# A change to a kernel

A Trainium2 kernel in raw Bass. Each change is traced through the code before it is run; then its result is given, and at the end why.

## The kernel

This version passes the check below. Parts that the changes do not touch are left out, as marked.

~~~python
from contextlib import ExitStack
import concourse.bass as bass
from concourse import mybir
F32 = mybir.dt.float32
F16 = mybir.dt.float16
BF16 = mybir.dt.bfloat16
I32 = mybir.dt.int32
ALU = mybir.AluOpType
ACT = mybir.ActivationFunctionType
AX_X = mybir.AxisListType.X
ds = bass.ds
P = 128
BANK = 512
EXPONENT_BITS = 0x7F800000
HALF_TOP = 14
def attention_pair_kernel(nc, x, wf, bf, wg, bg, wh, bh, gamma0, wq, bq, wk, bk, wv, bv, gamma1, out):
    B, H, W, C = x.shape
    N = H * W
    CK = wf.shape[1]
    T = N // P
    C1 = C + 1
    CH = 2 * BANK
    NCH = N // CH
    BPC = CH // P
    KS = 4 * CK
    KM = KS + 2
    HIGH = 2 * KS
    KX = HIGH + KS + 1
    UP = 12
    MAX_UP = 15
    GFW = 2 * CK
    PW = GFW + C
    PAIRS = BPC // 2
    RT = T // BPC
    ATN = N // BANK
    ATS = T * ATN
    U0 = 8
# ... lines 38 to 51 stand in the diff
    SQ = CH // SUMS
    GROUP = 4
    ADDS = T // GROUP * (GROUP - 1) - 1
    TILES = BPC * ATN
    UNITS = 2 * NCH
# ... lines 57 to 63 left out
    with ExitStack() as ctx:
        def sb(name, shape, dt):
            return ctx.enter_context(nc.sbuf_tensor(name, shape, dt))
        def sem(name):
            return ctx.enter_context(nc.semaphore(name))
        score_banks = ctx.enter_context(nc.psum_tensor("score_banks", [P, 4, BANK], F32))
        sum_banks = ctx.enter_context(nc.psum_tensor("sum_banks", [P, 4, BANK], F32))
# ... lines 71 to 75 left out
        b0 = sb("b0", [P, PW], F32)
# ... lines 77 to 96 left out
        ident = sb("ident", [P, P], F32)
        ident_h = sb("ident_h", [P, P], F16)
        ones_h = sb("ones_h", [P, 1], F16)
        ones_w = sb("ones_w", [P, P // SUMS], F32)
        credit = sb("credit", [P, 14], F32)
        proj = sb("proj", [P, 2, T, PW], F32)
        fg_high = sb("fg_high", [P, T, 2, CK], F16)
        fg_low = sb("fg_low", [P, T, 2, CK], F16)
# ... lines 105 to 111 left out
        g_stack = sb("g_stack", [P, T, P], F16)
        f_stack = sb("f_stack", [P, T, P], F16)
        c_stack = sb("c_stack", [P, 2, BPC, KM], F16)
        g_tr = sb("g_tr", [P, 2, N], F16)
# ... lines 116 to 125 stand in the diff
        k_high = sb("k_high", [P, N], F16)
        k_low = sb("k_low", [P, N], F16)
        v1 = sb("v1", [P, T, C], F32)
# ... lines 129 to 143 left out
        w_in, x_loaded, y_stored = sem("w_in"), sem("x_loaded"), sem("y_stored")
        ident_zero, stack_zero, ident_f, ident_ready, const_ready = sem("ident_zero"), sem("stack_zero"), sem("ident_f"), sem("ident_ready"), sem("const_ready")
        w_ready = sem("w_ready")
        xt_ps, xt_dve = sem("xt_ps"), sem("xt_dve")
        pj_ps, pj_act = sem("pj_ps"), sem("pj_act")
        high_ready, low_ready, g_stacked, f_stacked = sem("high_ready"), sem("low_ready"), sem("g_stacked"), sem("f_stacked")
        pool_go = sem("pool_go")
# ... lines 151 to 156 stand in the diff
        x_abs_ready, bound_ps, w1s_ready = sem("x_abs_ready"), sem("bound_ps"), sem("w1s_ready")
        coef_ps, coef_sb = sem("coef_ps"), sem("coef_sb")
        v1_ps, v1_sb, v1_biased, h_biased = sem("v1_ps"), sem("v1_sb"), sem("v1_biased"), sem("h_biased")
        qk_ps, high_done, low_done = sem("qk_ps"), sem("high_done"), sem("low_done")
        k_copied = [sem(f"k_copied_{j}") for j in range(NCH)]
        s_ready, bias_ready, exp1_done, pv1_done = sem("s_ready"), sem("bias_ready"), sem("exp1_done"), sem("pv1_done")
        row_ready, chunk_w_ready = sem("row_ready"), sem("chunk_w_ready")
# ... lines 164 to 169 stand in the diff
        o_dve, o_ps = sem("o_dve"), sem("o_ps")
        block = ctx.enter_context(nc.Block())
        N_W = 25
# ... lines 173 to 178 left out
        pair_a, pair_b = score_banks[:, 0:2, :], score_banks[:, 2:4, :]
        pair_c, pair_d = sum_banks[:, 2:4, :], sum_banks[:, 0:2, :]
# ... lines 181 to 190 left out
        def _(sp):
            def load(image):
                sp.dma_start(x_in[:, :, :], x_t[image]).then_inc(x_loaded, 16)
# ... lines 194 to 208 left out
            sp.dma_start(b1v[:, :], bv.partition_broadcast(P)).then_inc(w_in, 16)
            sp.dma_start(hb_raw[:, :], bh.unsqueeze(1)).then_inc(w_in, 16)
            sp.dma_start(gammas[:, 0:1], gamma0.partition_broadcast(P)).then_inc(w_in, 16)
            sp.dma_start(gammas[:, 1:2], gamma1.partition_broadcast(P)).then_inc(w_in, 16)
            sp.wait_ge(xt_ps, RT)
            load(1 % B)
            sp.wait_ge(xt_ps, 2 * RT)
            load(2 % B)
            with sp.Fori(0, B) as image:
# ... lines 218 to 229 stand in the diff
            sp.wait_ge(y_stored, 16 * (NCH * B + FREE))
        @block.gpsimd
        def _(pool):
            nc.gpsimd.memset(ident[:], 0.0).then_inc(ident_zero, 1)
# ... lines 234 to 237 left out
            nc.gpsimd.tensor_copy(ident_h[:], ident[:]).then_inc(ident_ready, 1)
            nc.gpsimd.memset(g_stack[:], 0.0).then_inc(const_ready, 1)
            nc.gpsimd.memset(f_stack[:], 0.0).then_inc(stack_zero, 1)
            nc.gpsimd.memset(c_stack[:], 0.0).then_inc(const_ready, 1)
            pool.wait_ge(stack_zero, 1)
            nc.gpsimd.memset(f_stack[:, :, KS:KM], 2.0 ** MAX_UP).then_inc(const_ready, 1)
            nc.gpsimd.memset(ones_w[:], 1.0).then_inc(const_ready, 1)
            nc.gpsimd.memset(ones_h[:], 1.0).then_inc(const_ready, 1)
            nc.gpsimd.memset(credit[:, 0:1], 0.0).then_inc(exp0_done, FREE_ST)
            nc.gpsimd.memset(credit[:, 1:2], 0.0).then_inc(a_used, FREE_A)
            nc.gpsimd.memset(credit[:, 2:3], 0.0).then_inc(pv0_done, FREE_E0)
# ... lines 249 to 287 stand in the diff
                if i == 0:
                    return
                pool.wait_ge(exp0_done, step + 1 + FREE_ST)
                if i == 1:
                    pool.wait_ge(pv0_done, (image * NCH + max(q - 1, 0)) * T + FREE_E0)
                    nc.gpsimd.tensor_tensor(acc, e_whole[:, 0, :], e_whole[:, 1, :], ALU.add).then_inc(e_added, 1)
                    return
# ... lines 295 to 312 stand in the diff
                for k in range(PAIRS):
                    t = r * BPC + 2 * k
                    mm = nc.tensor.transpose(bank[:, k * P:(k + 1) * P],
                                             x_in[:, t:t + 2, :].rearrange("p a c -> p (a c)"), ident[:, :])
                mm.then_inc(xt_ps, 1)
            def project0(par, r, pair):
                for k in range(PAIRS):
                    cols = slice((r * PAIRS + k) * P, (r * PAIRS + k + 1) * P)
                    for a in range(2):
                        rows = slice(a * C, (a + 1) * C)
                        mm = nc.tensor.matmul(pair[:, a, k * P:k * P + PW], x_tr[par][rows, cols], w0[rows, :],
                                              start=True, stop=True)
                mm.then_inc(pj_ps, 1)
            def project_v(half, pair):
                for k in range(T // 4):
                    cols = slice((half * (T // 4) + k) * P, (half * (T // 4) + k + 1) * P)
                    for a in range(2):
                        rows = slice(a * C, (a + 1) * C)
                        mm = nc.tensor.matmul(pair[:, a, k * C:(k + 1) * C], mid_tr[rows, cols], w1v[rows, :],
                                              start=True, stop=True)
                mm.then_inc(v1_ps, 1)
            def project_qk(par, r, pair):
                for a in range(2):
                    rows = slice(a * C, (a + 1) * C)
                    mm = nc.tensor.matmul(pair[:, a, :], w1s[rows, par, :], mid_tr[rows, r * BANK:(r + 1) * BANK],
# ... lines 338 to 343 left out
            def turn_stack(n, bank):
                src = f_stack if n % 2 == 0 else g_stack
                out = bank.bitcast(F16)
                for k in range(BPC):
                    block_of = k if n % 2 == 0 else 2 * (k % PAIRS) + k // PAIRS
                    mm = nc.tensor.transpose(out[:, k * P:(k + 1) * P], src[:, (n // 2) * BPC + block_of, :], ident_h[:, :])
                mm.then_inc(unit_ps, 1)
            def max_pass_tiles(ahead, blk, js, banks=2):
                image, par, q = ahead
                for j in js:
                    pe.wait_ge(a_used, image * ATS + q * TILES + blk * ATN + j + 1 + FREE_A - banks)
                    nc.tensor.matmul(sum_banks[:, (2 + j % banks) % 4, :],
                                     g_tr[HIGH:KX, par, q * CH + blk * P:q * CH + (blk + 1) * P],
# ... lines 357 to 363 stand in the diff
                    mm = nc.tensor.matmul(score_banks[0:KM, half + k // 4, (k % 4) * P:(k % 4 + 1) * P],
                                          c_stack[:, (q + 1) % 2, k, :], ident_h[:, :], start=True, stop=True)
                mm.then_inc(mrow_ps, 1)
            def first_max_rows():
                pe.wait_ge(a_used, TILES + EARLY * ATN + FREE_A)
                pe.wait_ge(max_split, 1)
                for k in range(BPC):
                    mm = nc.tensor.matmul(score_banks[0:KM, k // 4, (k % 4) * P:(k % 4 + 1) * P],
                                          c_stack[:, 0, k, :], ident_h[:, :], start=True, stop=True)
                mm.then_inc(mrow_ps, 1)
            def scores0(image, par, q, i, ahead=None, blk=None, js=()):
                pe.wait_ge(exp0_done, image * NCH * T + q * T + i + 1)
                for h in range(2):
                    mm = nc.tensor.matmul(score_banks[:, 2 * (i % 2) + h, :], f_tr[0:KM, par, i * P:(i + 1) * P],
                                          g_tr[0:KM, par, q * CH + h * BANK:q * CH + (h + 1) * BANK],
                                          start=True, stop=True)
                    if h == 1:
                        mm.then_inc(st_ready, 1)
                    if js:
                        max_pass_tiles(ahead, blk, js[h:h + 1])
            def values0(image, par, q, i):
# ... lines 385 to 390 stand in the diff
                                          skip_group_check=True)
                if i == T - 1:
                    mm.then_inc(v0_full, 1)
                    return
                if on_pool(i):
                    mm.then_inc(pv0_done, 1)
# ... lines 397 to 399 left out
                sum_of(e_whole[:, i % U0, :], i == GROUP - 1, False).then_inc(pv0_done, 1)
            def last_sums0(image, q):
                sum_of(e_whole[:, (T - 1) % U0, :], False, False)
                pe.wait_ge(e_added, (image * NCH + q + 1) * ADDS)
                sum_of(e_sum[:, q % 2, :], False, True).then_inc(pv0_done, 1)
            def sum_of(terms, first, final):
                for c in range(SUMS):
                    rows = slice(c * (P // SUMS), (c + 1) * (P // SUMS))
# ... lines 408 to 420 stand in the diff
                return (image, par, q) if q < NCH else (image + 1, 1 - par, q - NCH)
# ... lines 422 to 435 stand in the diff
                    if i < LAST:
                        scores0(image, par, q, i, after(image, par, q + 1), EARLY + i // 4, tiles)
                    else:
                        scores0(image, par, q, i, after(image, par, q + 2), (i - LAST) // 4, tiles)
                    if i == MROW_AT:
                        max_rows(image, q)
                    if q == 0 or i > CATCH_AT:
                        if i >= LAG0:
                            values0(image, par, q, i - LAG0)
                    elif i < LAG0:
                        values0(image, par, q - 1, T - LAG0 + i)
                    elif i == LAG0:
# ... lines 448 to 453 stand in the diff
                            values0(image, par, q, i - LAG0)
            def scores1(image, i, k, u):
                pe.wait_ge(bias_ready, image * STEPS1 + k + 1)
                for h in range(2):
                    col = (u % NCH) * CH + h * BANK
                    bank = score_banks[:, 2 * (u % 2) + h, :]
                    for k_part in (k_high, k_low):
                        for c in range(2):
                            mm = nc.tensor.matmul(bank[c * C:(c + 1) * C, :], q_split[:, query_col(i) + c * C:query_col(i) + (c + 1) * C],
                                                  k_part[:, col:col + BANK], start=k_part is k_high, stop=k_part is k_low,
                                                  skip_group_check=True)
                mm.then_inc(s_ready, 1)
            def values1(image, t, u):
# ... lines 467 to 470 left out
                pe.wait_ge(exp1_done, image * STEPS1 + t * U1 + u + 1)
                for half in range(2):
                    mm = nc.tensor.matmul(sum_banks[half * C:(half + 1) * C, j, :],
                                          v_scaled[:, u // NCH, j, :], half_of_chunk(u, half),
# ... lines 475 to 481 stand in the diff
                                                 ident[:, :])
                    mm.then_inc(o_ps, 1)
# ... lines 484 to 529 left out
            pe.wait_ge(unit_sb, 2 * UNITS)
            first_max_rows()
            def image_steps(image, par):
                for q in range(NCH):
                    chunk0(image, par, q)
                ahead, last = image + 2, NCH - 1
                pe.wait_ge(a_used, ((image + 1) * NCH + 1) * TILES + EARLY * ATN + FREE_A)
                pe.wait_ge(w1s_ready, image + 1)
# ... lines 538 to 551 stand in the diff
                        pe.wait_ge(mid_ready, image * NCH + 4 + FREE)
                        project_qk(par, 3, pair_d)
# ... lines 554 to 556 left out
                    elif u == 2:
                        pe.wait_ge(x_loaded, 16 * (ahead + 1))
                        pe.wait_ge(low_done, 2 * (image * NCH + 4))
# ... lines 560 to 568 left out
                    elif u == 5:
                        pe.wait_ge(xt_dve, ahead * RT + 4)
                        project0(par, 1, pair_c)
                        pe.wait_ge(pj_act, ahead * RT + 1)
                        project0(par, 2, pair_d)
                    elif u == 6:
                        pe.wait_ge(pj_act, ahead * RT + 2)
# ... lines 576 to 586 stand in the diff
                            pe.wait_ge(pj_act, ahead * RT + 3)
                        if t == 1 and u == 1:
                            pe.wait_ge(pj_act, ahead * RT + 4)
                        if not first or u >= LAG1:
# ... lines 591 to 595 left out
                pe.wait_ge(f_stacked, (ahead + 1) * 4)
                pe.wait_ge(g_stacked, (ahead + 1) * 4)
                for n in range(4):
                    pe.wait_ge(bias_ready, (image + 1) * STEPS1 - (1 if n < 2 else 0) + FREE_S1)
                    turn_stack(n, score_banks[:, n, :])
                pe.wait_ge(unit_sb, ahead * UNITS + 1)
# ... lines 602 to 609 stand in the diff
            with pe.Fori(0, B // 2) as two:
                for par in range(2):
                    image_steps(two * 2 + par, par)
        @block.scalar
        def _(act):
            def max_rows(chunk, place, bank):
                act.wait_ge(mrow_ps, chunk + 1)
                nc.scalar.copy(g_cols[KS:KM, place * CH:(place + 1) * CH].rearrange("p (a n) -> p a n", a=2),
                               score_banks[KS:KM, bank:bank + 2, :]).then_inc(mrow_sb, 1)
            def copy_values0(image, q):
# ... lines 620 to 625 stand in the diff
                    if i == MROW_AT:
                        max_rows(image * NCH + q + 1, (par * NCH + q + 1) % (2 * NCH), 2 * ((i + 1) % 2))
                    act.wait_ge(st_ready, step + 1)
                    act.wait_ge(pv0_done, step + 1)
# ... lines 630 to 633 left out
                    nc.scalar.activation(e_whole[:, i % U0, :].rearrange("p (a n) -> p a n", a=2),
                                         score_banks[:, 2 * (i % 2):2 * (i % 2) + 2, :],
                                         ACT.Exp, bias=no_bias[:, 0:1], scale=down0[:, par:par + 1]
# ... lines 637 to 642 stand in the diff
                               pair_cols(pair)[:, :, :, 0:PW]).then_inc(pj_act, 1)
            def projected_v(image, half, pair):
                act.wait_ge(v1_ps, 2 * image + half + 1)
                nc.scalar.copy(v1[:, half * (T // 2):(half + 1) * (T // 2), :].rearrange("p (k a) c -> p a k c", a=2),
                               pair.rearrange("p a (k c) -> p a k c", c=C)).then_inc(v1_sb, 1)
# ... lines 648 to 653 left out
            def k_first(image, par, r, pair):
                high(image, par, r, pair, k_high, slice(C, P))
            def turned_unit(image, n, bank, par):
                act.wait_ge(unit_ps, image * UNITS + n + 1)
                dst = f_tr if n % 2 == 0 else g_tr
# ... lines 659 to 663 left out
            for image in range(2):
                for n in range(UNITS):
                    turned_unit(image, n, score_banks[:, n % 4, :], image)
            max_rows(0, 0, 0)
            def image_steps(image, par):
# ... lines 669 to 684 stand in the diff
                        act.wait_ge(bias_ready, step + 1 + FREE_S1)
                        nc.scalar.activation(e_whole[:, u, :], e_whole[:, u, :], ACT.Exp, bias=exp_bias[:, u:u + 1],
# ... lines 687 to 700 left out
                for n in range(4):
                    turned_unit(ahead, n, score_banks[:, n, :], par)
# ... lines 703 to 710 stand in the diff
                for par in range(2):
                    image_steps(two * 2 + par, par)
        @block.vector
        def _(dve):
            class Chain:
# ... lines 716 to 719 left out
                def link(self, ins):
                    self.count(ins)
                    self.wait()
                def wait(self):
                    dve.wait_ge(dve_step, self.base + self.n)
            chain = Chain()
            nc.vector.memset(bound_in[C:C1, :], 1.0).then_inc(const_ready, 1)
            def weights():
# ... lines 728 to 740 left out
                nc.vector.tensor_copy(mid_t[:, :], sum_banks[0:C, 0, 0:P]).then_inc(coef_sb, 1)
                dve.wait_ge(coef_ps, 2)
# ... lines 743 to 752 stand in the diff
                nc.vector.tensor_copy(x_tr[par][:, r * BANK:(r + 1) * BANK], bank).then_inc(xt_dve, 1)
            def scan_x(image, par):
                dve.wait_ge(xt_dve, (image + 1) * RT)
# ... lines 756 to 759 left out
                nc.vector.reduce_max(x_abs[:, :], x_abs2[:, :], AX_X).then_inc(x_abs_ready, 1)
            def scales(image, par, bank):
# ... lines 762 to 770 left out
                nc.vector.tensor_scalar(w1s[:, par, :], w1[:, :], up[:, 0:1], None, ALU.mult).then_inc(w1s_ready, 1)
            def block_max(chunk, blk, js, banks=2):
                for j in js:
                    dve.wait_ge(a_ready, chunk * TILES + blk * ATN + j + 1)
# ... lines 775 to 782 stand in the diff
                    tiles = range(2 * (i % 4), 2 * (i % 4) + 2)
                    if i < LAST:
# ... lines 785 to 803 stand in the diff
                cols = slice(q * BANK, (q + 1) * BANK)
                chain.link(nc.vector.tensor_tensor(sum_banks[:, 1, :], sum_banks[:, 1, :], v_sb[:, :], ALU.mult))
                nc.vector.tensor_tensor(mid_tr[:, cols], sum_banks[:, 1, :], x_tr[par][:, cols], ALU.add
                                        ).then_inc(mid_ready, 1)
            def rebase(value):
                chain.base, chain.n = value, 0
            def low(image, par, r, pair, dst, high_part, rows, out_rows, n):
                dve.wait_ge(high_done, 2 * (image * NCH + r) + n + 1)
                nc.vector.scalar_tensor_tensor(chunk_of(dst[out_rows, :], r), pair[rows, :, :],
# ... lines 813 to 821 stand in the diff
                dve.wait_ge(pj_act, (image + 1) * RT)
                chain.link(nc.vector.tensor_tensor(fg_of(par), fg_of(par), b0[:, 0:GFW].unsqueeze(1)
                                                   .to_broadcast([P, T, GFW]), ALU.add))
# ... lines 825 to 866 left out
            dve.wait_ge(f_stacked, 4)
            dve.wait_ge(g_stacked, 4)
            fg_scales(1)
            fg_scaled(1, 1)
            fg_high_part(1, 1)
# ... lines 872 to 878 stand in the diff
            def image_steps(image, par):
                start = image * PER_IMAGE + START
# ... lines 881 to 895 stand in the diff
                    chain.link(nc.vector.tensor_tensor_reduce(
                        out=part_scr[:, :], in0=part_sum[:, par, :], in1=chunk_w[:, par, :], scale=1.0, scalar=0.0,
                        op0=ALU.mult, op1=ALU.add, accum_out=row_sum1[:, par:par + 1]))
                    chain.link(nc.vector.reciprocal(inv_sum1[:, par:par + 1], row_sum1[:, par:par + 1]))
                    chain.count(nc.vector.tensor_scalar(norm_w[:, par, :], chunk_w[:, par, :], inv_sum1[:, par:par + 1],
                                                       None, ALU.mult))
                def weigh_values(i, par):
                    chain.wait()
# ... lines 904 to 909 left out
                def steps1(t, first, n=0):
                    for u in range(U1):
# ... lines 912 to 914 left out
                        dve.wait_ge(pv1_done, k + 1)
                        nc.vector.tensor_scalar(e_whole[:, u, :], score_banks[:, 2 * (u % 2):2 * (u % 2) + 2, :]
                                                .rearrange("p a n -> p (a n)"), neg_down[:, par:par + 1], None, ALU.mult, ALU.min,
                                                accum_out=exp_bias[:, u:u + 1]).then_inc(bias_ready, 1)
                        if j == NCH - 1:
                            dve.wait_ge(bias_ready, k + 1 + FREE_S1)
# ... lines 921 to 928 stand in the diff
                        if n == 1 and u == 0:
                            fg_bias(image + 2, par)
# ... lines 931 to 948 left out
                with dve.Fori(5, T // 2) as t:
                    rebase(start + L0 + LINK_PIECES + t * (2 * LINK_BLOCK) - LINK_W)
                    steps1(t, False)
                    assert chain.n == 2 * LINK_BLOCK
                rebase(start + PER_IMAGE - LINK_W - LINK_BOUND)
                scan_x(image + 2, par)
# ... lines 955 to 968 stand in the diff
                for par in range(2):
                    image_steps(two * 2 + par, par)
# ... lines 971 to 988 left out
~~~

## The check

Each version is built for the chip and then run in the instruction-level simulator with its race detector on. The run must end, and the outputs must be finite and agree with the reference within bounds. A version can fail by a data race, a semaphore race, a deadlock, NaN or inf, wrong values, a read of memory that it has not written, or a refusal by the build. The simulator fills memory that was never written with NaN and refuses most reads of bytes that still belong to an earlier tile. The race detector takes semaphore waits and drains, with what follows from them, as order. Queue order serves between TensorE's matmuls and transposes, except in the row-tile case below; on another engine it does not order a compute instruction's write after an earlier compute instruction's read, whatever the distance. It also counts as data races, when nothing orders them, two engines on one PSUM bank and 32-partition quadrant, reads included; two matmuls from different row tiles of one tiling mode into one bank and quadrant; and two Pool instructions in which different Q7 cores both read or both write the same 16 partitions, the cores being counted from each operand's start partition. A wait on an engine's compute instruction covers its earlier compute instructions. Most reads of SBUF or PSUM bytes last written under another tensor's name are refused, padding included.

## Change 1, to the kernel above

~~~diff
--- before.py
+++ after.py
@@ -38,14 +38,17 @@
     U1 = 2 * NCH
     LAG0 = 4
     LAG1 = 7
+    STACK_AT, H_PARTS = 7, 8
+    BACK = (2, 3, 0, 1)
     STEPS0, STEPS1 = NCH * T, T * NCH
     FREE_ST, FREE_A, FREE_E0, FREE_S1, FREE_E1 = 2, 4, U0, 2, U1
-    FREE = 1
+    FREE, FREE_Y = 1, 3
     EARLY = U0 // 4
     LAST = T - U0
     MROW_AT = LAST + 2
-    SPREAD_AT = 5
-    FINISH_AT = 6
+    PICK_AT = 5
+    SPREAD_AT = 6
+    FINISH_AT = 7
     CATCH_AT = 8
     DELAY = 1
     SUMS = 4
@@ -116,10 +119,11 @@
         f_tr = sb("f_tr", [P, 2, N], F16)
         tile_max = sb("tile_max", [P, BPC, ATN], F32)
         row_max0 = sb("row_max0", [P, BPC], F32)
-        max_rest = sb("max_rest", [P, BPC], F32)
+        c_whole = sb("c_whole", [P, BPC], F32)
         v_sb = sb("v_sb", [P, BANK], F32)
         e_sum = sb("e_sum", [P, 2, CH], F32)
-        inv_d = sb("inv_d", [P, SQ], F32)
+        d_sb = sb("d_sb", [P, SQ], F32)
+        inv_sum0 = sb("inv_sum0", [P, BPC], F32)
         e_whole = sb("e_whole", [P, U1, CH], F32)
         o_tr = sb("o_tr", [P, NCH, BANK], F32)
         q_split = sb("q_split", [P, N], F16)
@@ -151,6 +155,7 @@
         fg_abs_ready, fg_top_ready = sem("fg_abs_ready"), sem("fg_top_ready")
         unit_ps, unit_sb = sem("unit_ps"), sem("unit_sb")
         a_ready, a_used = sem("a_ready"), sem("a_used")
+        row_max_ready, c_high_ready = sem("row_max_ready"), sem("c_high_ready")
         max_split, mrow_ps, mrow_sb = sem("max_split"), sem("mrow_ps"), sem("mrow_sb")
         st_ready, exp0_done, pv0_done = sem("st_ready"), sem("exp0_done"), sem("pv0_done")
         mid_ready = sem("mid_ready")
@@ -164,6 +169,7 @@
         y_act, y_dve = sem("y_act"), sem("y_dve")
         dve_step = sem("dve_step")
         h_weighted, v0_full, v0_copied = sem("h_weighted"), sem("v0_full"), sem("v0_copied")
+        d_copied, sums_picked = sem("d_copied"), sem("sums_picked")
         inv_ready, inv_spread = sem("inv_ready"), sem("inv_spread")
         e_added = sem("e_added")
         v_scaled_ready = sem("v_scaled_ready")
@@ -218,12 +224,13 @@
                 for j in range(NCH):
                     cols = slice(j * CH, (j + 1) * CH)
                     for part, done in ((k_high, high_done), (k_low, low_done)):
-                        sp.wait_ge(done, 2 * (image * NCH + j + 1))
+                        sp.wait_ge(done, 2 * (image * NCH + j) + 1)
                         sp.dma_start(part[0:C, cols], part[C:P, cols]).then_inc(k_copied[j], 16)
+                following = (image + 3) % B
                 sp.wait_ge(xt_ps, (image + 3) * RT)
-                load((image + 3) % B)
+                load(following)
                 for j in range(NCH):
-                    sp.wait_ge(y_act if j % 2 == 0 else y_dve, image * (NCH // 2) + j // 2 + 1 + FREE)
+                    sp.wait_ge(y_act if j < 2 else y_dve, image * (NCH // 2) + j % 2 + 1 + (FREE_Y if j < 2 else FREE))
                     sp.dma_start(out_t[image, :, j * BPC:(j + 1) * BPC, :],
                                  y_out[:, j * BPC:(j + 1) * BPC, :]).then_inc(y_stored, 16)
             sp.wait_ge(x_loaded, (3 + B) * 16)
@@ -249,39 +256,75 @@
             nc.gpsimd.memset(credit[:, 3:4], 0.0).then_inc(bias_ready, FREE_S1)
             nc.gpsimd.memset(credit[:, 4:5], 0.0).then_inc(pv1_done, FREE_E1)
             nc.gpsimd.memset(no_bias[:], 0.0).then_inc(const_ready, 1)
-            for n, (free, by) in enumerate(((y_act, FREE), (y_dve, FREE), (mid_ready, FREE), (y_stored, 16 * FREE),
+            for n, (free, by) in enumerate(((y_act, FREE_Y), (y_dve, FREE), (mid_ready, FREE), (y_stored, 16 * FREE),
                                                (v0_copied, FREE))):
                 nc.gpsimd.memset(credit[:, 8 + n:9 + n], 0.0).then_inc(free, by)
             pool.wait_ge(const_ready, N_CONST)
             pool.wait_ge(h_weighted, 2)
-            def stack(image, after_units=True):
+            def split_max(chunk, place):
+                pool.wait_ge(row_max_ready, chunk + 1)
+                c_high, c_low = c_stack[:, place % 2, :, KS], c_stack[:, place % 2, :, KS + 1]
+                pool.sem_inc(pool_go, 1)
+                nc.gpsimd.tensor_scalar(c_high, row_max0[:, :], -2.0 ** -MAX_UP, None, ALU.mult).then_inc(c_high_ready, 1)
+                nc.gpsimd.tensor_scalar(c_whole[:, :], row_max0[:, :], -2.0 ** -MAX_UP, None, ALU.mult
+                                        ).then_inc(c_high_ready, 1)
+                pool.wait_ge(c_high_ready, 2 * (chunk + 1))
+                nc.gpsimd.tensor_tensor(c_low, c_whole[:, :], c_high, ALU.subtract).then_inc(max_split, 1)
+            def top_of_all(image):
                 pool.wait_ge(fg_abs_ready, image + 1)
                 pool.sem_inc(pool_go, 1)
                 nc.gpsimd.partition_all_reduce(fg_top[:, :], fg_abs[:, :], P,
                                                bass.bass_isa.ReduceOp.max).then_inc(fg_top_ready, 1)
-                one = ones_h[:, :].unsqueeze(2).unsqueeze(3).to_broadcast([P, T, 2, CK])
-                for half, (part, ready) in enumerate(((fg_high, high_ready), (fg_low, low_ready))):
+            one = ones_h[:, :].unsqueeze(2).unsqueeze(3).to_broadcast([P, T, 2, CK])
+            def stack_f(half, second):
+                src = (fg_high, fg_low)[half][:, :, 1, :].unsqueeze(2).to_broadcast([P, T, 2, CK])
+                col = 2 * CK * half + HIGH * second
+                dst = f_stack[:, :, col:col + 2 * CK].rearrange("p t (r c) -> p t r c", r=2)
+                nc.gpsimd.tensor_tensor(dst, src, one, ALU.mult).then_inc(f_stacked, 1)
+            def stack_g(half, second):
+                src = (fg_high, fg_low)[half][:, :, 0, :].unsqueeze(2).to_broadcast([P, T, 2, CK])
+                col = HIGH * second
+                dst = g_stack[:, :, col:col + KS].rearrange("p t (r a c) -> p t r a c", r=2, a=2)[:, :, :, half, :]
+                nc.gpsimd.tensor_tensor(dst, src, one, ALU.mult).then_inc(g_stacked, 1)
+            def stack(image):
+                top_of_all(image)
+                for half, ready in enumerate((high_ready, low_ready)):
                     pool.wait_ge(ready, image + 1)
-                    if after_units and half == 0:
+                    if image > 0 and half == 0:
                         pool.wait_ge(unit_ps, image * UNITS)
-                    src = part[:, :, 1, :].unsqueeze(2).to_broadcast([P, T, 2, CK])
-                    for col in (2 * CK * half, HIGH + 2 * CK * half):
-                        dst = f_stack[:, :, col:col + 2 * CK].rearrange("p t (r c) -> p t r c", r=2)
-                        nc.gpsimd.tensor_tensor(dst, src, one, ALU.mult).then_inc(f_stacked, 1)
-                    src = part[:, :, 0, :].unsqueeze(2).to_broadcast([P, T, 2, CK])
-                    for col in (0, HIGH):
-                        dst = g_stack[:, :, col:col + KS].rearrange("p t (r a c) -> p t r a c", r=2, a=2)[:, :, :, half, :]
-                        nc.gpsimd.tensor_tensor(dst, src, one, ALU.mult).then_inc(g_stacked, 1)
-            def bias_h(image, par):
-                pool.wait_ge(pj_act, (image + 1) * RT)
-                h = proj[:, par, :, GFW:PW]
-                nc.gpsimd.tensor_tensor(h, h, b0[:, GFW:PW].unsqueeze(1).to_broadcast([P, T, C]), ALU.add
-                                        ).then_inc(h_biased, 1)
+                    for second in range(2):
+                        stack_f(half, second)
+                    for second in range(2):
+                        stack_g(half, second)
+            def bias_h(par, first, n):
+                h = proj[:, par, first:first + n, GFW:PW]
+                nc.gpsimd.tensor_tensor(h, h, b0[:, GFW:PW].unsqueeze(1).to_broadcast([P, n, C]), ALU.add
+                                        ).then_inc(h_biased, n * H_PARTS // T)
             def bias_v(image, half):
                 pool.wait_ge(v1_sb, 2 * image + half + 1)
                 v = v1[:, half * (T // 2):(half + 1) * (T // 2), :]
                 nc.gpsimd.tensor_tensor(v, v, b1v[:, :].unsqueeze(1).to_broadcast([P, T // 2, C]), ALU.add
                                         ).then_inc(v1_biased, 1)
+            def second_layer(image, par):
+                ahead = image + 2
+                bias_v(image, 0)
+                bias_v(image, 1)
+                top_of_all(ahead)
+                for part in range(8):
+                    if part == 0:
+                        pool.wait_ge(high_ready, ahead + 1)
+                        pool.wait_ge(unit_ps, ahead * UNITS)
+                    if part == 4:
+                        pool.wait_ge(low_ready, ahead + 1)
+                    pool.wait_ge(bias_ready, image * STEPS1 + (STACK_AT + part) * NCH + 3 + FREE_S1)
+                    if part % 4 < 2:
+                        stack_f(part // 4, part % 2)
+                    else:
+                        stack_g(part // 4, part % 2)
+                pool.wait_ge(pj_act, (ahead + 1) * RT)
+                for part in range(H_PARTS):
+                    pool.wait_ge(bias_ready, image * STEPS1 + (STACK_AT + 8 + part) * NCH + 3 + FREE_S1)
+                    bias_h(par, part * (T // H_PARTS), T // H_PARTS)
             def add_probs(image, q, i):
                 step = image * NCH * T + q * T + i
                 acc = e_sum[:, q % 2, :]
@@ -295,18 +338,19 @@
                 pool.wait_ge(e_added, (image * NCH + q) * ADDS + adds_with(i) - 1)
                 nc.gpsimd.tensor_tensor(acc, acc, e_whole[:, i % U0, :], ALU.add).then_inc(e_added, 1)
             for par in range(2):
-                stack(par, par == 1)
-                bias_h(par, par)
+                stack(par)
+                pool.wait_ge(pj_act, (par + 1) * RT)
+                bias_h(par, 0, T)
+            split_max(0, 0)
             with pool.Fori(0, B // 2) as two:
                 for par in range(2):
                     for q in range(NCH):
                         for i in range(T):
+                            if i == LAST:
+                                split_max((two * 2 + par) * NCH + q + 1, par * NCH + q + 1)
                             if on_pool(i):
                                 add_probs(two * 2 + par, q, i)
-                    bias_v(two * 2 + par, 0)
-                    bias_v(two * 2 + par, 1)
-                    stack(two * 2 + par + 2)
-                    bias_h(two * 2 + par + 2, par)
+                    second_layer(two * 2 + par, par)
         @block.tensor
         def _(pe):
             def turn_x(r, bank):
@@ -357,7 +401,7 @@
                                      f_tr[HIGH:KX, par, j * BANK:(j + 1) * BANK], start=True, stop=True).then_inc(a_ready, 1)
             def max_rows(image, q):
                 step = image * NCH * T + q * T + MROW_AT
-                pe.wait_ge(max_split, image * NCH + q + 1)
+                pe.wait_ge(max_split, image * NCH + q + 2)
                 pe.wait_ge(exp0_done, step - 1 + 1 + FREE_ST)
                 half = 2 * ((MROW_AT + 1) % 2)
                 for k in range(BPC):
@@ -385,6 +429,8 @@
                 pe.wait_ge(exp0_done, image * NCH * T + q * T + i + 1 + FREE_ST)
                 if i == 0:
                     pe.wait_ge(v0_copied, image * NCH + q + FREE)
+                    if q == 0:
+                        pe.wait_ge(y_act, image * (NCH // 2) + FREE_Y)
                 for half in range(2):
                     mm = nc.tensor.matmul(sum_banks[half * C:(half + 1) * C, 0, :], proj[:, par, i, GFW:PW],
                                           e_whole[:, i % U0, half * BANK:(half + 1) * BANK], start=i == 0, stop=i == T - 1,
@@ -408,13 +454,20 @@
                     mm = nc.tensor.matmul(sum_banks[rows, 1, 0:SQ], ones_w[:, :], terms[:, c * SQ:(c + 1) * SQ],
                                           start=first, stop=final, skip_group_check=True)
                 return mm
+            def pick0(image, q):
+                pe.wait_ge(d_copied, image * NCH + q + 1)
+                one_of_each = ident[:, :].rearrange("p (c r) -> p c r", c=SUMS)[:, :, 0]
+                for k in range(SQ // P):
+                    mm = nc.tensor.matmul(sum_banks[:, 1, SQ + k * SUMS:SQ + (k + 1) * SUMS], d_sb[:, k * P:(k + 1) * P],
+                                          one_of_each, start=True, stop=True, skip_group_check=True)
+                mm.then_inc(sums_picked, 1)
             def spread0(image, q):
                 pe.wait_ge(inv_ready, image * NCH + q + 1)
-                for part in range(2):
+                for k in range(BPC // 2):
                     for half in range(2):
-                        row = (half * 2 + part) * (P // SUMS)
-                        mm = nc.tensor.matmul(sum_banks[half * C:(half + 1) * C, 1, part * SQ:(part + 1) * SQ],
-                                              ident[:, row:row + 1].to_broadcast([P, C]), inv_d[:, :],
+                        b = half * (BPC // 2) + k
+                        mm = nc.tensor.matmul(sum_banks[half * C:(half + 1) * C, 1, k * P:(k + 1) * P],
+                                              inv_sum0[:, b:b + 1].to_broadcast([P, C]), ident[:, :],
                                               start=True, stop=True, skip_group_check=True)
                 mm.then_inc(inv_spread, 1)
             def after(image, par, q):
@@ -422,14 +475,13 @@
             def chunk0(image, par, q):
                 if q == 0:
                     pe.wait_ge(bias_ready, image * STEPS1 + FREE_S1)
-                    pe.wait_ge(h_biased, image + 1)
+                    pe.wait_ge(h_biased, (image + 1) * H_PARTS)
                     pe.wait_ge(unit_sb, (image + 2) * UNITS)
                 pe.wait_ge(mrow_sb, image * NCH + q + 1)
                 for i in range(T):
                     step = image * NCH * T + q * T + i
                     tiles = range(2 * (i % 4), 2 * (i % 4) + 2)
                     if q == 0 and i == 0:
-                        pe.wait_ge(y_act, image * (NCH // 2) + FREE)
                         pe.wait_ge(y_dve, image * (NCH // 2) + FREE)
                     if i == MROW_AT + 1:
                         pe.wait_ge(mrow_sb, image * NCH + q + 2)
@@ -448,6 +500,8 @@
                         last_sums0(image, q - 1)
                     else:
                         values0(image, par, q, i - LAG0 - DELAY)
+                        if i == PICK_AT:
+                            pick0(image, q - 1)
                         if i == SPREAD_AT:
                             spread0(image, q - 1)
                         if i == CATCH_AT:
@@ -475,7 +529,7 @@
                                           start=i == 0, stop=True, skip_group_check=True)
                 mm.then_inc(pv1_done, 1)
             def turn_back(image):
-                for j in range(NCH):
+                for j in BACK:
                     pe.wait_ge(o_dve, image * NCH + j + 1)
                     for k in range(BANK // P):
                         mm = nc.tensor.transpose(sum_banks[:, j, k * P:(k + 1) * P], o_tr[:, j, k * P:(k + 1) * P],
@@ -538,14 +592,19 @@
                 pe.wait_ge(mid_ready, image * NCH + 3 + FREE)
                 project_qk(par, 0, pair_c)
                 values0(image, par, last, T - 4)
+                def first_scores():
+                    pe.wait_ge(low_done, 2 * (image * NCH + 2))
+                    pe.wait_ge(k_copied[0], 32 * (image + 1))
+                    scores1(image, 0, 0, 0)
                 pe.wait_ge(exp0_done, (image + 1) * NCH * T - 1 + FREE_ST)
                 project_qk(par, 1, pair_a)
                 for i in range(T - 3, T):
                     values0(image, par, last, i)
                 last_sums0(image, last)
                 project_qk(par, 2, pair_b)
+                pick0(image, last)
+                first_scores()
                 spread0(image, last)
-                pe.wait_ge(low_done, 2 * (image * NCH + 1))
                 project_v(0, pair_c)
                 def between_scores(u):
                     if u == 0:
@@ -576,11 +635,12 @@
                         project0(par, 3, pair_c)
                 def steps1(t, first):
                     for u in range(U1):
-                        if first and u < 2:
-                            pe.wait_ge(low_done, 2 * (image * NCH + 2 + u))
-                        if first and u < NCH:
+                        if first and u == 1:
+                            pe.wait_ge(low_done, 2 * (image * NCH + 3))
+                        if first and 0 < u < NCH:
                             pe.wait_ge(k_copied[u], 32 * (image + 1))
-                        scores1(image, t * 2 + u // NCH, t * U1 + u, u)
+                        if not first or u > 0:
+                            scores1(image, t * 2 + u // NCH, t * U1 + u, u)
                         if first:
                             between_scores(u)
                         if first and u == LAG1:
@@ -602,8 +662,12 @@
                 bound_of_qk(ahead, score_banks[:, 0, :])
                 for u in range(NCH, U1):
                     values1(image, T // 2 - 1, u)
-                pe.wait_ge(w1s_ready, ahead + 1)
-                for n in range(4, UNITS):
+                    if u == NCH + 1:
+                        pe.wait_ge(w1s_ready, ahead + 1)
+                        for n in range(4, 6):
+                            pe.wait_ge(unit_sb, ahead * UNITS + n - 3)
+                            turn_stack(n, score_banks[:, n - 4, :])
+                for n in range(6, UNITS):
                     pe.wait_ge(unit_sb, ahead * UNITS + n - 3)
                     turn_stack(n, score_banks[:, n - 4, :])
                 turn_back(image)
@@ -620,6 +684,9 @@
                 act.wait_ge(v0_full, image * NCH + q + 1)
                 act.wait_ge(mid_ready, image * NCH + q + FREE)
                 nc.scalar.copy(v_sb[:, :], sum_banks[:, 0, :]).then_inc(v0_copied, 1)
+            def copy_sums0(image, q):
+                act.wait_ge(pv0_done, (image * NCH + q + 1) * T + FREE_E0)
+                nc.scalar.copy(d_sb[:, :], sum_banks[:, 1, 0:SQ]).then_inc(d_copied, 1)
             def chunk0(image, par, q):
                 for i in range(T):
                     step = image * NCH * T + q * T + i
@@ -637,6 +704,8 @@
                                          ).then_inc(exp0_done, 1)
                     if q > 0 and i == LAG0 - 1:
                         copy_values0(image, q - 1)
+                    if q > 0 and i == LAG0:
+                        copy_sums0(image, q - 1)
             def projected0(image, par, r, pair):
                 act.wait_ge(pj_ps, image * RT + r + 1)
                 nc.scalar.copy(proj[:, par, r * BPC:(r + 1) * BPC, :].rearrange("p (k a) n -> p a k n", a=2),
@@ -669,16 +738,17 @@
                 for q in range(NCH):
                     chunk0(image, par, q)
                 ahead = image + 2
+                k_first(image, par, 0, pair_c)
                 q_high(image, par, 0, pair_c)
-                k_first(image, par, 0, pair_c)
+                k_first(image, par, 1, pair_a)
                 q_high(image, par, 1, pair_a)
-                k_first(image, par, 1, pair_a)
                 copy_values0(image, NCH - 1)
+                copy_sums0(image, NCH - 1)
+                k_first(image, par, 2, pair_b)
                 q_high(image, par, 2, pair_b)
-                k_first(image, par, 2, pair_b)
                 projected_v(image, 0, pair_c)
+                k_first(image, par, 3, pair_d)
                 q_high(image, par, 3, pair_d)
-                k_first(image, par, 3, pair_d)
                 def steps1(t, first):
                     for u in range(U1):
                         step = image * STEPS1 + t * U1 + u
@@ -703,8 +773,8 @@
                 for n in range(4, UNITS):
                     turned_unit(ahead, n, score_banks[:, n - 4, :], par)
                 act.wait_ge(y_stored, (image * NCH + FREE) * 16)
-                for j in range(0, NCH, 2):
-                    act.wait_ge(o_ps, image * NCH + j + 1)
+                for j in BACK[2:]:
+                    act.wait_ge(o_ps, image * NCH + BACK.index(j) + 1)
                     nc.scalar.copy(y_out[:, j * BPC:(j + 1) * BPC, :].rearrange("p k c -> p (k c)"), sum_banks[:, j, :]
                                    ).then_inc(y_act, 1)
             with act.Fori(0, B // 2) as two:
@@ -743,10 +813,10 @@
                 chain.count(nc.vector.reduce_max(x_coef[:, :], sum_banks[:, 1, 0:P], AX_X))
                 chain.link(nc.vector.reduce_max(b_coef_raw[:, :], sum_banks[:, 0, 0:P], AX_X))
                 nc.vector.tensor_scalar(b_coef[:, :], b_coef_raw[:, :], 2.0 ** -100, None, ALU.max).then_inc(coef_sb, 1)
-            LINK_PIECES, LINK_MAX, LINK_ATT = 7, 2, 1
+            LINK_PIECES, LINK_ATT = 7, 1
             LINK_BOUND, LINK_W = SCANS + 4, 3
             LINK_BLOCK = LINK_W
-            L0 = NCH * (LINK_MAX + LINK_ATT)
+            L0 = NCH * LINK_ATT
             PER_IMAGE = L0 + LINK_PIECES + T * LINK_BLOCK + LINK_BOUND
             def turned_x(image, par, r, bank):
                 dve.wait_ge(xt_ps, image * RT + r + 1)
@@ -775,8 +845,10 @@
                     nc.vector.reduce_max(tile_max[:, blk, j:j + 1], sum_banks[:, (2 + j % banks) % 4, :], AX_X
                                          ).then_inc(a_used, 1)
             def invert_sums0(image, q):
-                dve.wait_ge(pv0_done, (image * NCH + q + 1) * T + FREE_E0)
-                nc.vector.reciprocal(inv_d[:, :], sum_banks[:, 1, 0:SQ]).then_inc(inv_ready, 1)
+                dve.wait_ge(sums_picked, image * NCH + q + 1)
+                nc.vector.reciprocal(inv_sum0[:, :].rearrange("p (c k) -> p k c", c=SUMS),
+                                     sum_banks[:, 1, SQ:SQ + BPC].rearrange("p (k c) -> p k c", c=SUMS)
+                                     ).then_inc(inv_ready, 1)
             def chunk0(image, par, q):
                 ahead = image * NCH + q + 1
                 for i in range(T):
@@ -785,19 +857,18 @@
                         block_max(ahead, EARLY + i // 4, tiles)
                     else:
                         block_max(ahead + 1, (i - LAST) // 4, tiles)
-                    if q > 0 and i == LAG0:
+                    if q > 0 and i == PICK_AT:
                         invert_sums0(image, q - 1)
                     if q > 0 and i == FINISH_AT:
                         finish0(image, par, q - 1)
                     if i == LAST - 1:
-                        split_max(ahead, (par * NCH + q + 1) % (2 * NCH))
-            def split_max(chunk, place):
+                        row_max(ahead)
+            def row_max(chunk, first=False):
                 dve.wait_ge(a_used, (chunk + 1) * TILES + FREE_A)
-                c_high, c_low = c_stack[:, place % 2, :, KS], c_stack[:, place % 2, :, KS + 1]
-                chain.link(nc.vector.reduce_max(row_max0[:, :], tile_max[:, :, :], AX_X))
-                chain.link(nc.vector.tensor_scalar(c_high, row_max0[:, :], -2.0 ** -MAX_UP, None, ALU.mult))
-                nc.vector.scalar_tensor_tensor(c_low, row_max0[:, :], -2.0 ** -MAX_UP, c_high,
-                                               ALU.mult, ALU.subtract).then_inc(max_split, 1)
+                if not first:
+                    dve.wait_ge(max_split, chunk)
+                nc.vector.reduce_max(row_max0[:, :], tile_max[:, :, :], AX_X).then_inc(row_max_ready, 1)
+                dve.wait_ge(row_max_ready, chunk + 1)
             def finish0(image, par, q):
                 dve.wait_ge(inv_spread, image * NCH + q + 1)
                 dve.wait_ge(v0_copied, image * NCH + q + 1 + FREE)
@@ -813,9 +884,9 @@
                                                b1s[rows, par:par + 1], chunk_of(high_part[rows, :], r),
                                                ALU.add, ALU.subtract).then_inc(low_done, 1)
             def q_low(image, par, r, pair):
-                low(image, par, r, pair, q_split, q_split, slice(0, C), slice(C, P), 0)
+                low(image, par, r, pair, q_split, q_split, slice(0, C), slice(C, P), 1)
             def k_rest(image, par, r, pair):
-                low(image, par, r, pair, k_low, k_high, slice(C, P), slice(C, P), 1)
+                low(image, par, r, pair, k_low, k_high, slice(C, P), slice(C, P), 0)
             def fg_of(par):
                 return proj[:, par, :, 0:GFW]
             def fg_bias(image, par):
@@ -872,7 +943,7 @@
             fg_rest(1, 1)
             with dve.Fori(PIECES_AT, BPC) as blk:
                 block_max(0, blk, range(ATN), 4)
-            split_max(0, 0)
+            row_max(0, True)
             with dve.Fori(0, EARLY) as blk:
                 block_max(1, blk, range(ATN), 4)
             START = chain.n
@@ -881,15 +952,15 @@
                 rebase(start)
                 for q in range(NCH):
                     chunk0(image, par, q)
+                k_rest(image, par, 0, pair_c)
                 q_low(image, par, 0, pair_c)
-                k_rest(image, par, 0, pair_c)
+                k_rest(image, par, 1, pair_a)
                 q_low(image, par, 1, pair_a)
-                k_rest(image, par, 1, pair_a)
                 invert_sums0(image, NCH - 1)
-                q_low(image, par, 2, pair_b)
+                k_rest(image, par, 2, pair_b)
                 finish0(image, par, NCH - 1)
                 assert chain.n == L0
-                k_rest(image, par, 2, pair_b)
+                q_low(image, par, 2, pair_b)
                 def weigh_chunks(i, par):
                     dve.wait_ge(chunk_w_ready, image * T + i + 1)
                     dve.wait_ge(exp1_done, image * STEPS1 + (i + 1) * NCH)
@@ -921,8 +992,8 @@
                             nc.vector.tensor_reduce(neg_row1[:, odd:odd + 1], exp_bias[:, odd * NCH:(odd + 1) * NCH],
                                                     AX_X, ALU.min).then_inc(row_ready, 1)
                         if first and u == 0:
+                            k_rest(image, par, 3, pair_d)
                             q_low(image, par, 3, pair_d)
-                            k_rest(image, par, 3, pair_d)
                         if first and u in (2, 3):
                             for r in (2 * u - 4, 2 * u - 3):
                                 turned_x(image + 2, par, r, (pair_d if u == 2 else pair_c)[:, r % 2, :])
@@ -955,14 +1026,14 @@
                 weigh_chunks(T - 1, 1)
                 weigh_values(T - 1, 1)
                 scales(image + 2, par, score_banks[:, 0, :])
-                dve.wait_ge(pv1_done, (image + 1) * STEPS1 + FREE_E1)
                 for j in range(NCH):
+                    dve.wait_ge(pv1_done, (image + 1) * STEPS1 - (NCH - 1 - j) + FREE_E1)
                     nc.vector.scalar_tensor_tensor(out=o_tr[:, j, :], in0=sum_banks[:, j, :], scalar=gammas[:, 1:2],
                                                    in1=mid_tr[:, j * BANK:(j + 1) * BANK], op0=ALU.mult, op1=ALU.add
                                                    ).then_inc(o_dve, 1)
                 dve.wait_ge(y_stored, (image * NCH + FREE) * 16)
-                for j in range(1, NCH, 2):
-                    dve.wait_ge(o_ps, image * NCH + j + 1)
+                for j in BACK[:2]:
+                    dve.wait_ge(o_ps, image * NCH + BACK.index(j) + 1)
                     nc.vector.tensor_copy(y_out[:, j * BPC:(j + 1) * BPC, :].rearrange("p k c -> p (k c)"),
                                           sum_banks[:, j, :]).then_inc(y_dve, 1)
             with dve.Fori(0, B // 2) as two:
~~~

### Trace

1. The diff, in order.
 - Constants: `STACK_AT, H_PARTS = 7, 8`, `BACK = (2, 3, 0, 1)`, `FREE_Y` 3, `PICK_AT` 5, `SPREAD_AT` 6, `FINISH_AT` 7.
 - SBUF: `c_whole` for `max_rest`, `d_sb` for `inv_d`, new `inv_sum0` (32 bytes a partition). Semaphores: `row_max_ready`, `c_high_ready`, `d_copied`, `sums_picked`.
 - SP: K copies wait one count earlier; stores map j<2 to `y_act`.
 - Pool: `split_max` moves here; stacking and `bias_h` are cut into paced parts.
 - PE: `max_rows` waits +2; `y_act` wait moves to `values0`; `pick0` is new, `spread0` rewritten, first scores earlier, units 4 and 5 earlier, `turn_back` in `BACK` order.
 - Act: `copy_sums0`, K before Q, y copies of banks 0 and 1.
 - DVE: chain constants, `invert_sums0` on picked sums, `row_max`, K before Q, per-bank `o_tr`, y copies of banks 2 and 3.

2. Sizes. The loops fit T=32, NCH=4, BPC=8, SQ=256, ATN=8, TILES=64, LAST=24. SBUF growth is small, so no sum is needed.

3. Do the stores match? `turn_back` raises `o_ps` in order 2,3,0,1. DVE copies j=2 at count 1 and j=3 at 2; Act copies j=0 at 3 and j=1 at 4. SP at image 0 waits `y_act` 4 and 5 (credit 3) for j=0,1, and `y_dve` 2 and 3 for j=2,3. PE waits in `turn_back` on `o_dve` j+1, so DVE has finished reading bank j. All match.

4. Can PE reuse banks 0 and 1 too early? Step 0 writes only `score_banks` and `sum_banks` 2,3 (`(2 + j % banks) % 4`, banks=2), and these still wait on `y_dve`. Bank 0 is first written by `values0` i=0, behind `y_act >= 2*image + 3`; image 1 needs 5, which is both copies of image 0. Bank 1 follows later in PE order.

5. Max path on Pool. DVE `row_max(chunk)` waits `a_used`, then `max_split >= chunk`, writes `row_max0`, and waits on its own `row_max_ready` before `tile_max` is overwritten. Pool writes `c_high` and `c_whole`, both reading `row_max0`, and waits `c_high_ready` 2*(chunk+1), which covers both increments. It then writes `c_low`. The next write of `c_whole` waits `row_max_ready`, behind DVE's `max_split` wait, so the same-engine WAR is closed. The GPSIMD skill page asks for a wait when one Pool instruction uses another's output across cores; here a wait exists and all start at partition 0.

6. Is `c_stack` overwritten while PE reads it? Slot `place % 2` was read by `max_rows` of chunk-2. DVE's row maximum of this chunk rests on `a_ready` from later PE matmuls, and a wait covers earlier instructions. For q=0 `max_rows` waits 2: chunk 0 gave 1, chunk 1 gives 2. At q=3 of image 0 it waits 5, given by chunk 4.

7. Does Pool stall in a ring? At i=24 Pool needs DVE step 23, which needs PE tiles of step 23, hence exponentials through 21, and those slots need only additions well before 24. PE needs `max_split` at 26. No cycle appears.

8. New sums. `sum_of` leaves column c*256+x in rows 32c..32c+31. Act copies bank 1 columns 0:256 to `d_sb` after `last_sums0`'s `pv0_done`. `pick0` multiplies by `ident` columns 0,32,64,96, so output [m, 4k+c] is query c*256+k*128+m, block b=2c+k. DVE writes `inv_sum0` through `(c k)`, which is b=2c+k. `spread0` uses b=4*half+k and `ident`, giving query half*512+k*128+n at column k*128+n. The values are right.

9. Does `pick0`'s `start=True` hurt an open group in bank 1? The PSUM skill page says it clears the whole bank's bits on the quadrants. At step 5 PE has issued `values0` 0 (bank 0); the next `sum_of`, for i=3, comes at step 8, so no group is open there. Reads are ordered: `d_copied` before `pick0`, `sums_picked` before DVE reads, `inv_ready` before `spread0` overwrites columns 256..263. `d_sb` and `inv_sum0` reuse follows from `pv0_done` and `sums_picked` of the next chunk.

10. Step 8's `sum_of` against `finish0` at DVE step 7, both in bank 1: the lines before `sum_of` in `values0` are left out, so the guard cannot be seen. If it is a `mid_ready` wait, DVE can still provide it at step 7, since `inv_spread` comes from PE step 6.

11. Tail. Act does K0,Q0,K1,Q1, values, sums; DVE does k0,q0,k1,q1, invert. PE does `last_sums0`, `project_qk` 2, `pick0`, `first_scores`, `spread0`. `first_scores` waits `low_done` 4, available before DVE needs `sums_picked`, and `k_copied[0]`, whose copies wait `high_done` 1 and `low_done` 1, now the K increments. It overwrites `pair_a`, whose r=1 readers are finished at 4. Layer-2 DVE writes of `e_whole` wait behind PE's earlier `values0` and `last_sums0`, which waited `e_added`. `project_v` overwrites `pair_c` after count 4 as well, and u=1 waits 6 for `pair_b`.

12. Act reads rows 0:C of a pair while DVE reads rows C:P. With C=64 these are different quadrants, and each `low` waits its own `high_done` index (k n=0, q n=1).

13. Paced Pool work. Parts 0,1,4,5 give four `f_stacked`, the others four `g_stacked`; eight `bias_h` parts give 8, and the initial call 32*8//32=8. The last wait is (7+15)*4+3=91 of 128 steps, and these steps need none of the delayed results by the printed lines. The `unit_ps` wait precedes the first overwrite.

14. End of layer 2. Units 4 and 5 go into banks 0 and 1 after `w1s_ready` and `unit_sb` +1, +2. DVE's `scales` precedes its wait on `pv1_done`, so there is no ring. Bank j is read at total minus (3-j), after u=4+j, the last write of that bank.

15. Chain: `finish0` holds one link, so four give L0=4 and the assertion holds; `PER_IMAGE` and `START` follow.

16. No fault is found. The riskiest new access is `pick0` and `spread0` sharing bank 1 with Act and DVE, closed by `pe.wait_ge(d_copied, ...)` and `pe.wait_ge(inv_ready, ...)`. The forecast is a pass, with the unseen guard of step 10 as the main doubt.

Verdict before the run: it passes the check (chance of passing: 82 in 100).

### Result

The version passed the check. It also gave the right result on a Trainium2 chip.

## Why change 1 passed

A near version failed with a data race:

~~~text
RaceCondition: Single-core race (core 0)
READ(c_stack) without proper synchronization with prior op WRITE(c_stack) which is Pool instruction #70, but this READ is only synchronized with Pool instructions through #65.
Prior Instruction I-377 :  PL TensorScalarPtr out=[dt.float16@c_stack_set+304:[[544, 128], [34, 8]]] in=[dt.float32@row_max0_set:[[8, 128], [1, 8]], -0.000030517578125] op0=AluOpType.mult reverse0=False op1=AluOpType.bypass reverse1=False apply_transpose=False is_tensor_scalar_addr=False is_scalar_tensor_tensor=False is_tensor_tensor_scan=False negate_second_output=False 
[cut]
~~~

From that version to this one (the hunks that bear on the fault; 5 others are left out):

~~~diff
--- before.py
+++ after.py
@@ -402,5 +402,5 @@
             def max_rows(image, q):
                 step = image * NCH * T + q * T + MROW_AT
-                pe.wait_ge(max_split, image * NCH + q + 1)
+                pe.wait_ge(max_split, image * NCH + q + 2)
                 pe.wait_ge(exp0_done, step - 1 + 1 + FREE_ST)
                 half = 2 * ((MROW_AT + 1) % 2)
~~~

The near version breaks the hand-over of `c_stack`. Before the change DVE ran `split_max` at the end of its step `LAST - 1`. `max_rows` waited only `image * NCH + q + 1`, but was covered elsewhere: by step 26 PE had waited in `max_pass_tiles` on `a_used` from DVE instructions issued after that split. A wait on an engine's compute instruction covers its earlier compute instructions (the check's rule). Moving the split to Pool removes this cover, since `a_used` still comes from DVE.

Chunk 0's split raises `max_split` to 1 and chunk 1's raises it to 2. For image 0, q = 0, `max_rows` reads slot `(q + 1) % 2` = 1, which chunk 1 fills. `pe.wait_ge(max_split, image * NCH + q + 2)` asks for 2 and so covers both of its writes.

The near version asked for 1, which the earlier split already meets. The message agrees: the write to `c_stack` at offset 304 is slot 1 (one slot is 8 × 34 = 272 elements) plus column 32, the `c_high` column. It is Pool #70, and the read is synchronized only through #65. The reading instruction is not printed; it is likely the transpose matmul of `max_rows` at q = 0. On a chip an early read could take the slot's old contents; the near version on a chip is not run.

The trace in hindsight. The forecast was right. Step 6 decided it: "For q=0 `max_rows` waits 2: chunk 0 gave 1, chunk 1 gives 2." That is the count the near version lacked, though the step does not say that DVE order had protected the old wait, and step 16 names the bank 1 sharing as the riskiest access instead.

Steps 2 and 12 rest on shapes that are not printed (T=32, C=64). Step 10 rests on lines left out of `values0`, and step 11's order before DVE's layer-2 writes to `e_whole` on lines left out of `steps1`. The simulator pass settles these order doubts for the check; the chip run shows a right result, not that order.

To carry over. When a producer moves from one engine to another, recount each consumer's wait on its semaphore: a count one too low may have been covered only by a different semaphore of the old engine.
